# A change to a kernel

A Trainium2 kernel in raw Bass. Each change is traced through the code before it is run; then its result is given, and at the end why.

## The inputs

The reference program's inputs, by name, type and shape:

~~~text
x: float32 [4, 256, 128]
ctx_1024: float32 [4, 1601, 128]
L0_attn_wq: float32 [128, 128]
L0_attn_wk: float32 [128, 128]
L0_attn_wv: float32 [128, 128]
L0_attn_wo: float32 [128, 128]
L0_xattn_Wq: float32 [128, 128]
L0_xattn_Wk: float32 [128, 128]
L0_xattn_Wv: float32 [128, 128]
L0_xattn_Wo: float32 [128, 128]
L0_xattn_bq: float32 [128]
L0_xattn_bk: float32 [128]
L0_xattn_bv: float32 [128]
L0_xattn_bo: float32 [128]
L0_ffn_W1: float32 [512, 128]
L0_ffn_b1: float32 [512]
L0_ffn_W2: float32 [128, 512]
L0_ffn_b2: float32 [128]
L0_ffn_scale: float32 []
~~~

## The kernel

This version passes the check below. Parts that the changes do not touch are left out, as marked.

~~~python
from contextlib import ExitStack
import numpy as np
import concourse.bass as bass
from concourse import mybir
ALU = mybir.AluOpType
ACT = mybir.ActivationFunctionType
AX = mybir.AxisListType
F32 = mybir.dt.float32
BF16 = mybir.dt.bfloat16
P = 128
B = 4
S = 256
QT = S // P
D = 128
L = 1601
HA, DA = 2, 64
HX, DX = 16, 8
HF = 512
FJ = HF // P
EPS = 1e-5
UB = 4
KT_FULL = L // P
LAST = L - KT_FULL * P
KT = KT_FULL + 1
UNITS = B * UB
GU = 2 * KT
EB = 3
PB = 13
KC = 4
CW = (L + 3) // KC
LP = KC * CW
MU = 4 * QT * KC
NR = 4
K_PART = (0, 1, 2, 0, 1, 0)
Q_PART = (0, 0, 0, 1, 1, 2)
TERMS = len(K_PART)
RUNS = ((0, 3), (3, 5), (5, 6))
TR = TERMS * DX
MR = 3
KR = MR + TR
HALF = P // 2
VW = DX + 1
VQ = 4 * VW
TWO_ONES = np.array([0x3F803F80], np.uint32).view(np.float32)[0]
VPAD = KT * VQ + 32 - VW
W_COLS, C_COLS = {}, {}
def _columns(table, items):
    at = 0
    for name, width in items:
        table[name] = (at, at + width)
        at += width
    return at
W_N = _columns(W_COLS, [("Wk", D), ("bq", 1), ("bk", 1), ("bv", 1), ("bo", D), ("wq", D), ("wqs", D), ("wk", D), ("wks", D),
                        ("wv", D), ("wo", D), ("Wq", D), ("Wv", D),
                        ("Wo", D), ("W1", HF), ("W2", FJ * D), ("b1", FJ), ("b2", D), ("scale", 1)])
C_N = _columns(C_COLS, [("ident", P), ("pow", 2 * B), ("eps", QT), ("zero", 1),
                        ("cos", 2 * S), ("sin", 2 * S), ("mask", 3 * P),
                        ("select", 16), ("blocks", 4), ("ones", L), ("zeros", S)])
W_FIRST = W_COLS["Wv"][1]
C_FIRST = C_COLS["zero"][1]
C_HELD = C_COLS["blocks"][1]
def constants():
    c = np.zeros((P, C_N), np.float32)
    def put(name, v):
        a, b = C_COLS[name]
        c[:v.shape[0], a:b] = v.reshape(v.shape[0], b - a)
    put("ident", np.eye(P, dtype=np.float32))
    theta = np.exp(np.log(np.float32(10000.0)) * np.arange(DA // 2, dtype=np.float32) / np.float32(DA))
    angle = np.arange(S, dtype=np.float32)[None, :] * theta.astype(np.float32)[:, None]
    row = np.arange(P)
    scale = np.float32(DA ** -0.25)
    cos = np.cos(angle)[(row % DA) // 2] * scale
    sin = np.sin(angle)[(row % DA) // 2] * scale * np.where(row % 2, 1.0, -1.0)[:, None]
    put("cos", np.concatenate([cos, cos], 1).astype(np.float32))
    put("sin", np.concatenate([sin, sin], 1).astype(np.float32))
    causal = np.where(np.tril(np.ones((P, P), bool)), 0.0, -1e30).astype(np.float32)
    put("mask", np.concatenate([causal, np.zeros((P, P), np.float32), causal], 1))
    put("pow", np.full((P, 2 * B), -0.5, np.float32))
    put("eps", np.full((P, QT), EPS, np.float32))
    select = np.zeros((P, 4, 4), np.float32)
    for g, first in enumerate((1, 2, 9, 10)):
        for i in range(4):
            select[first + 2 * i, g, i] = 1.0
    put("select", select)
    put("blocks", np.eye(4, dtype=np.float32))
    put("ones", np.full((MR, L), TWO_ONES, np.float32))
    return c
SIDE = {
    (3, 0): [("ctx", 2)],
    (3, 1): [("prep", "ln1", 2)], (3, 3): [("post", "h0", -1), ("post", "h1", -1)], (3, 4): [("prep", "xT", 2)],
    (3, 7): [("prep", "qk", 2)], (3, 8): [("post", "out", -1)], (3, 9): [("prep", "qks", 2)],
    (0, 1): [("prep", "e0", 1), ("prep", "e1", 1)], (0, 4): [("prep", "soft", 1)], (0, 5): [("prep", "v", 1)],
    (0, 6): [("prep", "pn", 1), ("post", "OT", -1)], (0, 8): [("post", "Wo", -1)],
    (0, 9): [("prep", "K0", 1)], (0, 10): [("prep", "pT0", 1), ("prep", "pT1", 1)], (0, 11): [("prep", "K1", 1)],
    (0, 12): [("prep", "av", 1), ("post", "ln3", -1)],
    (1, 0): [("prep", "K2", 1)], (1, 1): [("prep", "wo", 1), ("post", "x3T", -1)], (1, 3): [("prep", "K3", 1)],
    (1, 4): [("prep", "ln2", 1), ("prep", "store0", 1)], (1, 6): [("prep", "x2T", 1)],
    (1, 8): [("prep", "q", 1), ("prep", "store1", 1)], (1, 9): [("prep", "split", 1)],
    (1, 11): [("post", "low", -1)],
    (2, 0): [("prep", "V0", 1)], (2, 3): [("prep", "V1", 1)], (2, 6): [("prep", "V2", 1)], (2, 8): [("prep", "V3", 1)],
    (2, 9): [("prep", "load", 1)],
}
SIDE_LAST = {
    (0, 6): [("post", "OT", -1)], (0, 8): [("post", "Wo", -1)], (0, 11): [("post", "ln3", -1)],
    (1, 0): [("post", "x3T", -1)], (1, 3): [("post", "low", -1)], (1, 10): [("post", "h0", -1), ("post", "h1", -1)],
    (2, 2): [("post", "out", -1)],
}
PREP_FIRST = ["ln1", "xT", "qk", "qks", "K0", "K1", "e0", "e1", "K2", "K3", "store0", "soft", "pn", "v", "pT0", "pT1",
              "av", "store1", "wo", "ln2", "x2T", "q", "split"]
PREP_SECOND = ["ln1", "xT", "qk", "qks"]
POST_LAST = ["OT", "Wo", "ln3", "x3T", "low0", "low1", "h0", "h1", "out"]
AHEAD = (14, 13, 7, 10)
AHEAD_FIRST = 6
COUNT = ((2, 1, 2, 2, 2, 2, 2, 2, 2, 2, 3, 2, 2), (3, 3, 2, 3, 2, 3, 3, 3, 3, 2, 2, 3, 3),
         (3, 3, 3, 3, 3, 3, 3, 3, 2, 2, 3, 2, 3), (3, 2, 2, 3, 3, 3, 2, 2, 3, 2, 2, 2, 2))
COUNT_FIRST = (3, 2, 3, 3, 2, 3, 3, 3, 2, 2, 2, 2, 3)
TURN_AT = (11, 11, 11, 10)
def ahead(v):
    return AHEAD_FIRST if v == 1 else AHEAD[v % UB]
def max_head(k):
    return 1 - k % 2
# ... lines 122 to 126 left out
    plan = []
# ... lines 128 to 131 left out
        for n, par in enumerate((first, 1 - first)):
# ... lines 133 to 148 left out
    assert not todo
    return plan
def start_plan():
    plan = [("prep", name, 0) for name in PREP_FIRST] + [("prep", name, 1) for name in PREP_SECOND]
    for i in range(4):
        plan += [("M", 0, k) for k in range(8 * i, 8 * i + 8)] + [("prep", f"V{i}", 0)]
    plan += [("prep", "load", 0), ("ctx", 1)] + [("M", 1, k) for k in range(4)] + [("mT", 0)]
    return plan + [("M", 1, k) for k in range(4, AHEAD_FIRST)]
START_PLAN = start_plan()
END_PLAN = ([("PV", UNITS - 1, KT - 2), ("PV", UNITS - 1, KT - 1), ("norm", UNITS - 1)] +
            [("post", name, B - 1) for name in POST_LAST])
PLAN = START_PLAN + [item for v in range(UNITS) for item in unit_plan(v)] + END_PLAN
ORDER = {item[1:3] + item[5:]: item[3] for item in PLAN if item[0] == "S"}
NO_SLOT = ("ln1", "ln2", "ln3", "soft", "store0", "store1", "split", "pn", "low", "load")
def ring_slots():
    slots = {}
    for item in PLAN:
        if item[0] in ("M", "mT", "norm", "prep", "post") and item[1] not in NO_SLOT:
            slots[item] = len(slots) % NR, len(slots) // NR
    return slots
RING = ring_slots()
def score_index(v, t, n):
    return GU * v + 2 * t + n
def decoder_kernel(nc, x, ctx_t, weights, consts, out):
    k_rows = nc.dram_tensor("k_rows", (B, TERMS, D, L), BF16, kind="Internal").ap()
    ffn_rows = nc.dram_tensor("ffn_rows", (B, 16, D), F32, kind="Internal").ap()
    q_rows = nc.dram_tensor("q_rows", (B, TERMS, D, S), BF16, kind="Internal").ap()
    with ExitStack() as ctx:
        def sb(name, shape, dt=F32):
            return ctx.enter_context(nc.sbuf_tensor(name, shape, dt))
        def sem(name):
            return ctx.enter_context(nc.semaphore(name))
        w_sb = sb("w_sb", [P, W_N])
        c_sb = sb("c_sb", [P, C_HELD])
        def W(name):
            return w_sb[:, W_COLS[name][0]:W_COLS[name][1]]
        def C(name, rows=P):
            return c_sb[0:rows, C_COLS[name][0]:C_COLS[name][1]]
        ident_bf = sb("ident_bf", [P, P], BF16)
        bq_scaled = sb("bq_scaled", [P, 1])
        x_all = sb("x_all", [P, B, QT, D])
        x1 = sb("x1", [P, QT, D])
        x1_bo = sb("x1_bo", [P, B, QT, D])
        stats1 = sb("stats1", [P, B * QT, 6])
        mv1 = sb("mv1", [P, B, QT, 2])
        var1 = sb("var1", [P, B * QT])
        rstd1 = sb("rstd1", [P, B, QT])
        stats2 = sb("stats2", [P, QT, 6])
        mv2 = sb("mv2", [P, QT, 2])
        var2 = sb("var2", [P, QT])
        rstd2 = sb("rstd2", [P, QT])
        stats3 = sb("stats3", [P, QT, 6])
        mv3 = sb("mv3", [P, QT, 2])
        var3 = sb("var3", [P, QT])
        rstd3 = sb("rstd3", [P, QT])
        xn1 = sb("xn1", [P, QT, D])
# ... lines 205 to 211 left out
        prob_self = sb("prob_self", [P, HA, 3 * P])
        prob_sum = sb("prob_sum", [P, QT, HA])
        prob_rsum = sb("prob_rsum", [P, QT, HA])
        prob_norm = sb("prob_norm", [P, HA, 3 * P])
        prob_self_t = sb("prob_self_t", [P, HA, 3 * P])
        attn_out_t = sb("attn_out_t", [P, S])
        xn2 = sb("xn2", [P, QT, D])
# ... lines 219 to 225 left out
        q_parts = sb("q_parts", [P, 3, S], BF16)
        v_aug = sb("v_aug", [P, UB, KT, 4, VW])
        k_unit = sb("k_unit", [P, UB, 2 * L], BF16)
        q_unit = sb("q_unit", [P, UB, 2, S], BF16)
# ... lines 230 to 239 left out
        x2 = sb("x2", [P, QT, D])
        x2_b2 = sb("x2_b2", [P, QT, D])
        xn3 = sb("xn3", [P, QT, D])
# ... lines 243 to 251 left out
        ring = [ctx.enter_context(nc.psum_tensor(f"ring{i}", [P, 512], F32)) for i in range(NR)]
        score = [ctx.enter_context(nc.psum_tensor(f"score{i}", [P, 512], F32)) for i in range(EB)]
        wsum = ctx.enter_context(nc.psum_tensor("wsum", [P, 512], F32))
# ... lines 255 to 257 left out
        tables_in = sem("tables_in")
# ... lines 259 to 263 left out
        filled = [sem(f"filled{i}") for i in range(NR)]
        drained = [sem(f"drained{i}") for i in range(NR)]
        stats1_set = sem("stats1_set")
        mv1_set = sem("mv1_set")
        var1_set = sem("var1_set")
        rstd1_set = sem("rstd1_set")
        ctx_in = sem("ctx_in")
        xn1_done = sem("xn1_done")
# ... lines 272 to 276 left out
        prsum_done = sem("prsum_done")
        norm_done = sem("norm_done")
# ... lines 279 to 281 left out
        rstd2_set = sem("rstd2_set")
        xn2_done = sem("xn2_done")
        q_split = sem("q_split")
        k_split = [sem("k_split0"), sem("k_split1")]
        keys_written = sem("keys_written")
        queries_written = sem("queries_written")
        unit_in = [sem(f"unit_in{u}") for u in range(UB)]
# ... lines 289 to 292 left out
        rstd3_set = sem("rstd3_set")
        xn3_done = sem("xn3_done")
# ... lines 295 to 309 left out
        def _(sp):
# ... lines 311 to 320 left out
            def wait_unit_free(b, u):
                if b:
                    sp.wait_ge(pv_done, KT * (UB * (b - 1) + u + 1))
            def load_keys(b, u):
                if u == 0:
                    sp.wait_ge(keys_written, 32 * len(RUNS) * (b + 1))
                wait_unit_free(b, u)
                for par in range(2):
                    at = 2 * DX * (2 * u + par)
                    sp.dma_start(k_unit[HALF * par + MR:HALF * par + KR, u, :],
                                 k_rows[b, :, at:at + 2 * DX, :].rearrange("t (d h) n -> t d (h n)", h=2))\
                        .then_inc(unit_in[u], 16)
            def load_queries(b, u):
                if u == 0:
                    sp.wait_ge(queries_written, 16 * len(RUNS) * (b + 1))
                for par in range(2):
                    at = 2 * DX * (2 * u + par)
                    sp.dma_start(q_unit[HALF * par + MR:HALF * par + KR, u, :, :].rearrange("p h n -> p (h n)"),
                                 q_rows[b, :, at:at + 2 * DX, :].rearrange("t (d h) n -> t d (h n)", h=2))\
                        .then_inc(unit_in[u], 16)
                    sp.dma_start(q_unit[HALF * par:HALF * par + MR, u, :, :].rearrange("p h n -> p (h n)").bitcast(F32),
                                 consts[0:MR, C_COLS["zeros"][0]:C_COLS["zeros"][1]]).then_inc(unit_in[u], 16)
            def load_values(b, u):
                if u == 0:
                    s, n = RING["prep", "V3", b]
                    sp.wait_ge(drained[s], n + 1)
                sp.dma_start(v_unit[:, u, 0:KT * VQ], v_aug[:, u, :, :, :].rearrange("p t j c -> p (t j c)"))\
                    .then_inc(values_in[u], 16)
            def load_unit(b, u):
                load_keys(b, u)
                load_queries(b, u)
                load_values(b, u)
            def load_rest(b):
                for u in range(1, UB):
                    load_keys(b, u)
                    load_queries(b, u)
            for item in PLAN:
# ... lines 358 to 360 left out
                    load_unit(b + 1, 2)
                    load_unit(b + 1, 3)
                elif kind == "ctx":
                    s, n = RING["prep", "V3", item[1] - 1]
                    sp.wait_ge(drained[s], n + 1)
                    sp.dma_start(ctx_sb[:, 0:L], ctx_t[item[1], :, :]).then_inc(ctx_in, 16)
                elif kind == "prep":
# ... lines 368 to 377 left out
                    elif name == "split":
                        sp.wait_ge(q_split, 4 * (b + 1))
                        for t0, t1 in RUNS:
                            sp.dma_start(q_rows[b, t0:t1, :, :].rearrange("t r n -> r t n"),
                                         q_parts[:, Q_PART[t0], :].unsqueeze(1).to_broadcast([P, t1 - t0, S]))\
                                .then_inc(queries_written, 16)
                        load_queries(b, 0)
                        if b == 0:
                            load_rest(b)
                    elif name == "load":
                        load_values(b, 0)
# ... lines 389 to 410 left out
        def _(pool):
            g = nc.gpsimd
            g.memset(ctx_sb[:, L:LP], 0.0)
            g.memset(v_aug[:, :, :, :, :].rearrange("p u t j c -> p (u t j c)"), 1.0)
            g.memset(v_unit[:, :, KT * VQ:VPAD], 0.0).then_inc(pads_set, 1)
            g.memset(y_out[:, :, :], 0.0).then_inc(y_free, 16)
            pool.wait_ge(consts_in, 16)
            pool.wait_ge(mv1_set, B * QT)
            g.tensor_scalar(var1[:, :], mv1[:, :, :, 1].rearrange("p b q -> p (b q)"), EPS, None, ALU.add)\
                .then_inc(var1_set, 1)
            pool.wait_ge(var1_set, 1)
            g.tensor_tensor(rstd1[:, :, :].rearrange("p b q -> p (b q)"), var1[:, :], C("pow"), ALU.pow)\
                .then_inc(rstd1_set, 1)
            pool.wait_ge(weights_in, 16)
            g.tensor_scalar(bq_scaled[:, :], W("bq"), DX ** -0.5, None, ALU.mult).then_inc(bq_set, 1)
            def first_part(to, src):
                return g.tensor_tensor(to, src, C("zero").to_broadcast([P, src.shape[1]]), ALU.add)
            for item in PLAN:
                kind = item[0]
                if kind == "M" and item[2] == MU - 1:
# ... lines 431 to 437 left out
                    g.tensor_tensor(max_rest[:, :], neg_max[:, v % 2, :], max_parts[:, :, 0], ALU.subtract)\
                        .then_inc(max_split, 1)
                    pool.wait_ge(max_split, 4 * v + 2)
                    first_part(max_parts[:, :, 1], max_rest[:, :]).then_inc(max_split, 1)
                    pool.wait_ge(max_split, 4 * v + 3)
                    g.tensor_tensor(max_parts[:, :, 2], max_rest[:, :], max_parts[:, :, 1], ALU.subtract)\
                        .then_inc(max_split, 1)
                elif kind == "prep":
                    name, b = item[1:]
                    if name == "K1" or name == "K3" and b:
                        h = int(name[1]) // 2
                        cols = slice(2 * CW * h, 2 * CW * (h + 1))
                        s, n = RING[item]
                        pool.wait_ge(drained[s], n + 1)
                        first_part(k_parts[:, 0, cols], k_full[:, cols]).then_inc(k_split[h], 1)
                        pool.wait_ge(k_split[h], 4 * b + 1)
                        g.tensor_tensor(k_rest[:, cols], k_full[:, cols], k_parts[:, 0, cols], ALU.subtract)\
                            .then_inc(k_split[h], 1)
# ... lines 456 to 460 left out
                    elif name == "wo":
                        pool.wait_ge(mv2_set, QT * (b + 1))
                        g.tensor_tensor(var2[:, :], mv2[:, :, 1], C("eps"), ALU.add).then_inc(var2_set, 1)
                        pool.wait_ge(var2_set, b + 1)
                        g.tensor_tensor(rstd2[:, :], var2[:, :], C("pow")[:, 0:QT], ALU.pow).then_inc(rstd2_set, 1)
                        g.tensor_tensor(x1_bo[:, b, :, :], x1[:, :, :],
                                        W("bo").unsqueeze(1).to_broadcast([P, QT, D]), ALU.add).then_inc(x1_bo_set, 1)
                    elif name == "split" and b:
                        s, n = RING["prep", "q", b]
                        pool.wait_ge(drained[s], n + 1)
                        first_part(q_parts[:, 0, :], q_full[:, :]).then_inc(q_split, 1)
                        pool.wait_ge(q_split, 4 * b + 1)
                        g.tensor_tensor(q_rest[:, :], q_full[:, :], q_parts[:, 0, :], ALU.subtract).then_inc(q_split, 1)
                        pool.wait_ge(q_split, 4 * b + 2)
                        first_part(q_parts[:, 1, :], q_rest[:, :]).then_inc(q_split, 1)
                        pool.wait_ge(q_split, 4 * b + 3)
                        g.tensor_tensor(q_parts[:, 2, :], q_rest[:, :], q_parts[:, 1, :], ALU.subtract)\
                            .then_inc(q_split, 1)
                    elif name == "pn":
                        pool.wait_ge(prsum_done, b + 1)
                        for q in range(QT):
                            cols = slice(0, P) if q == 0 else slice(P, 3 * P)
                            for h in range(HA):
                                last = g.tensor_scalar(prob_norm[:, h, cols], prob_self[:, h, cols],
                                                       prob_rsum[:, q, h:h + 1], None, ALU.mult)
                        last.then_inc(norm_done, 1)
                    elif name == "qks":
                        for part in ("qk", "qks"):
                            s, n = RING["prep", part, b]
                            pool.wait_ge(drained[s], n + 1)
                        g.tensor_tensor(qk_rot[:, :], rope_a[:, :], rope_b[:, :], ALU.add).then_inc(qk_done, 1)
                elif kind == "post" and item[1] == "Wo":
                    b = item[2]
                    pool.wait_ge(mv3_set, QT * (b + 1))
                    g.tensor_tensor(var3[:, :], mv3[:, :, 1], C("eps"), ALU.add).then_inc(var3_set, 1)
                    pool.wait_ge(var3_set, b + 1)
                    g.tensor_tensor(rstd3[:, :], var3[:, :], C("pow")[:, 0:QT], ALU.pow).then_inc(rstd3_set, 1)
                    g.tensor_tensor(x2_b2[:, :, :], x2[:, :, :],
                                    W("b2").unsqueeze(1).to_broadcast([P, QT, D]), ALU.add).then_inc(x2_b2_set, 1)
                elif kind == "post" and item[1] == "low":
                    b = item[2]
                    pool.wait_ge(even_in, 16 * (b + 1))
                    s, n = RING["post", "x3T", b]
                    pool.wait_ge(drained[s], n + 1)
                    for i in range(4):
                        g.tensor_scalar(w1_add[:, D * i:D * (i + 1)], even[:, i, :], xn3_t[:, 2 * i + 2:2 * i + 3],
# ... lines 507 to 512 left out
                    pool.wait_ge(add_done, 8 * b + 4)
                    g.tensor_tensor(w1_all[:, :], w1_add[:, :], W("W1"), ALU.add).then_inc(low_done, 1)
                    pool.wait_ge(add_done, 8 * b + 8)
                    g.tensor_tensor(w2_all[:, :], w2_add[:, :], W("W2"), ALU.add).then_inc(low_done, 1)
        @block.vector
        def _(dve):
            v_ = nc.vector
            dve.wait_ge(x_in, 16)
            for i in range(B * QT):
                v_.bn_stats(stats1[:, i, :], x_all[:, i // QT, i % QT, :]).then_inc(stats1_set, 1)
            for i in range(B * QT):
                dve.wait_ge(stats1_set, i + 1)
                v_.bn_aggr(mv1[:, i // QT, i % QT, :], stats1[:, i, :]).then_inc(mv1_set, 1)
            dve.wait_ge(consts_in, 16)
            v_.tensor_copy(ident_bf[:, :], C("ident")).then_inc(ident_set, 1)
            def take(item):
                s, n = RING[item]
                dve.wait_ge(filled[s], n + 1)
                return s, n
            def wait_drained(item):
                s, n = RING[item]
                dve.wait_ge(drained[s], n + 1)
            def maximum(item):
                v, k = item[1:]
                par = v % 2
                hp, q, c, head = k // (2 * QT * KC), k // (2 * KC) % QT, k // 2 % KC, max_head(k)
                s, n = take(item)
                v_.tensor_reduce(part_max[:, par, q, head, hp, c:c + 1], ring[s][:, 0:CW], AX.X, ALU.max)\
                    .then_inc(drained[s], 1)
                if k == MU - 1:
                    dve.wait_ge(drained[s], n + 1)
                    v_.tensor_reduce(neg_max[:, par, :],
                                     part_max[:, par, :, :, :, :].rearrange("p q a h c -> p (q a h) c"),
                                     AX.X, ALU.max, negate=True).then_inc(unit_max_done, 1)
            def norm(item):
                b, u = divmod(item[1], UB)
                s, n = take(item)
                got = ring[s][:, 0:S].rearrange("p (q j c) -> p q j c", q=QT, j=4)
                v_.reciprocal(unit_rsum[:, u % 2, :, :], got[:, :, :, DX]).then_inc(unit_rsum_done, 1)
                dve.wait_ge(unit_rsum_done, item[1] + 1)
                for q in range(QT):
                    last = v_.tensor_tensor(
                        x_ctx[:, q, 4 * DX * u:4 * DX * (u + 1)].rearrange("p (j c) -> p j c", j=4),
                        got[:, q, :, 0:DX], unit_rsum[:, u % 2, q, :].unsqueeze(2).to_broadcast([P, 4, DX]), ALU.mult)
                last.then_inc(drained[s], 1)
            def prep(item):
                name, nb = item[1:]
                if name == "ln1":
                    dve.wait_ge(rstd1_set, 1)
                    for q in range(QT):
                        last = v_.tensor_scalar(xn1[:, q, :], x_all[:, nb, q, :], mv1[:, nb, q, 0:1],
                                                rstd1[:, nb, q:q + 1], ALU.subtract, ALU.mult)
                    last.then_inc(xn1_done, 1)
                elif name == "qk":
                    dve.wait_ge(tables_in, 16)
# ... lines 568 to 595 left out
                elif name == "split" and nb == 0:
# ... lines 597 to 601 left out
                    v_.tensor_copy(q_parts[:, 1, :], q_rest[:, :]).then_inc(q_split, 1)
                    dve.wait_ge(q_split, 3)
                    v_.tensor_tensor(q_parts[:, 2, :], q_rest[:, :], q_parts[:, 1, :], ALU.subtract)\
                        .then_inc(q_split, 1)
                elif name == "pn":
                    dve.wait_ge(soft_done, nb + 1)
                    v_.reciprocal(prob_rsum[:, :, :], prob_sum[:, :, :]).then_inc(prsum_done, 1)
                elif name == "wo":
                    s, n = take(item)
                    v_.tensor_tensor(x1[:, :, :].rearrange("p q d -> p (q d)"), ring[s][:, 0:S],
                                     x_all[:, nb, :, :].rearrange("p q d -> p (q d)"), ALU.add)\
                        .then_inc(drained[s], 1)
                    dve.wait_ge(drained[s], n + 1)
                    for q in range(QT):
                        v_.bn_stats(stats2[:, q, :], x1[:, q, :]).then_inc(stats2_set, 1)
# ... lines 617 to 684 left out
        def _(act):
            a_ = nc.scalar
            def take(item):
                s, n = RING[item]
                act.wait_ge(filled[s], n + 1)
                return s, n
            def exponential(item):
                i = score_index(*item[1:4])
                rows = P if item[2] < KT_FULL else LAST
                if i >= PB:
                    act.wait_ge(pv_done, (i - PB) // 2 + 1)
                act.wait_ge(scores_ready, i + 1)
                a_.activation(probs[0:rows, i % PB, :], score[i % EB][0:rows, :], ACT.Exp)\
                    .then_inc(probs_done, 1)
            def unit_sums(v):
                act.wait_ge(pv_done, KT * (v + 1))
                a_.activation(unit_ctx[:, :], wsum[:, 0:S], ACT.Copy).then_inc(unit_ctx_done, 1)
            def max_rows(item):
                s, n = take(item)
                for par in range(2):
                    rows = slice(HALF * par, HALF * par + MR)
                    last = a_.activation(q_unit[rows, item[1] % UB, :, :].rearrange("p h n -> p (h n)"),
                                         ring[s][rows, 0:S].bitcast(BF16), ACT.Copy)
                last.then_inc(drained[s], 1)
            def prep(item):
                name, nb = item[1:]
                if name in ("xT", "av", "x2T"):
                    s, n = take(item)
                    to = {"xT": xn1_t, "av": attn_out_t, "x2T": xn2_t}[name]
                    a_.activation(to[:, :], ring[s][:, 0:S], ACT.Copy).then_inc(drained[s], 1)
                elif name == "v":
                    s, n = take(item)
                    a_.activation(v_self[:, :, :].rearrange("p q d -> p (q d)"), ring[s][:, 0:S], ACT.Copy)\
                        .then_inc(drained[s], 1)
                elif name == "soft":
                    act.wait_ge(rowmax_done, nb + 1)
                    for q in range(QT):
                        cols = slice(0, P) if q == 0 else slice(P, 3 * P)
                        for h in range(HA):
                            last = a_.activation(prob_self[:, h, cols], energy[:, h, cols], ACT.Exp,
                                                 bias=neg_rowmax[:, q, h:h + 1], accum_out=prob_sum[:, q, h:h + 1])
                    last.then_inc(soft_done, 1)
                elif name in ("pT0", "pT1"):
                    s, n = take(item)
                    a_.activation(prob_self_t[:, int(name[2]), :], ring[s][:, 0:3 * P], ACT.Copy)\
                        .then_inc(drained[s], 1)
                elif name in ("K0", "K1", "K2", "K3"):
                    c = int(name[1])
                    s, n = take(item)
                    a_.activation(k_full[:, CW * c:CW * (c + 1)], ring[s][:, 0:CW], ACT.Identity, bias=W("bk"))\
                        .then_inc(drained[s], 1)
                elif name in ("V0", "V1", "V2", "V3"):
                    if name == "V0":
                        act.wait_ge(pads_set, 1)
                        if nb:
                            for u in range(UB):
                                act.wait_ge(values_in[u], 16 * nb)
                    t0 = 4 * int(name[1])
                    tn = min(4, KT_FULL - t0)
                    s, n = take(item)
                    for quad in range(UB if tn else 0):
                        last = a_.activation(v_aug[:, quad, t0:t0 + tn, :, 0:DX],
                                             ring[s][:, :].rearrange("p (t u j c) -> p u t j c", u=UB, j=4, c=DX)
                                             [:, quad, 0:tn, :, :], ACT.Copy)
                    if t0 + 4 > KT_FULL:
                        last = a_.activation(v_aug[0:LAST, :, KT_FULL, :, 0:DX],
                                             ring[s][0:LAST, D * tn:D * (tn + 1)]
                                             .rearrange("p (u j c) -> p u j c", u=UB, j=4), ACT.Copy)
                    last.then_inc(drained[s], 1)
                elif name == "q":
                    act.wait_ge(bq_set, 1)
                    s, n = take(item)
                    a_.activation(q_full[:, :], ring[s][:, 0:S], ACT.Identity, bias=bq_scaled[:, :],
                                  scale=DX ** -0.5).then_inc(drained[s], 1)
            def post(item):
                name, pb = item[1:]
                if name == "OT":
# ... lines 762 to 785 left out
        def _(pe):
# ... lines 787 to 790 left out
            def take(item, after=()):
                s, n = RING[item]
                for name in after:
                    slot, m = RING[item[0], name, item[2]]
                    if slot != s:
                        pe.wait_ge(drained[slot], m + 1)
                if n:
                    pe.wait_ge(drained[s], n)
                return s
# ... lines 800 to 826 left out
            def maximum(item):
                v, k = item[1:]
                u = v % UB
                hp, q, c, head = k // (2 * QT * KC), k // (2 * KC) % QT, k // 2 % KC, max_head(k)
                if k == 0:
                    pe.wait_ge(unit_in[u], 96 * (v // UB + 1))
                    if v < UB:
                        pe.wait_ge(ones_in, 32)
                s = take(item)
                rows = slice(HALF * head, HALF * head + KR)
# ... lines 837 to 839 left out
            def turn_max(item):
                pe.wait_ge(max_split, 4 * (item[1] + 1))
                s = take(item)
                for par in range(2):
                    for hp in range(2):
                        for q in range(QT):
                            at = S * hp + P * q
                            last = turn(ring[s][HALF * par:HALF * par + MR, :].bitcast(BF16)[:, at:at + P],
                                        max_parts[:, 4 * q + 2 * par + hp, :], ident_bf[:, :])
                last.then_inc(filled[s], 1)
            def norm(item):
                pe.wait_ge(unit_ctx_done, item[1] + 1)
                s = take(item)
                for q in range(QT):
                    last = turn(ring[s][:, P * q:P * (q + 1)], unit_ctx[:, P * q:P * (q + 1)], C("ident"))
                last.then_inc(filled[s], 1)
            def turn_tokens(item, src, after=()):
                s = take(item, after)
                for q in range(QT):
                    last = turn(ring[s][:, P * q:P * (q + 1)], src[:, q, :], C("ident"))
                last.then_inc(filled[s], 1)
            def prep(item):
# ... lines 862 to 913 left out
                elif name in ("K0", "K1", "K2", "K3"):
                    pe.wait_ge(ctx_in, 16 * (nb + 1))
                    pe.wait_ge(pads_set, 1)
                    s = take(item)
                    at = CW * int(name[1])
                    mm(ring[s][:, 0:CW], W("Wk"), ctx_sb[:, at:at + CW], start=True, stop=True)\
                        .then_inc(filled[s], 1)
                elif name in ("V0", "V1", "V2", "V3"):
                    s = take(item)
                    t0 = 4 * int(name[1])
                    for t in range(t0, min(t0 + 4, KT)):
                        keys = P if t < KT_FULL else LAST
                        last = mm(ring[s][0:keys, D * (t - t0):D * (t - t0 + 1)],
                                  ctx_sb[:, P * t:P * t + keys], W("Wv"), start=True, stop=True)
                    last.then_inc(filled[s], 1)
            def post(item):
                name, pb = item[1:]
                if name == "OT":
# ... lines 932 to 984 left out
def kernel(**inputs):
# ... lines 986 to 989 left out
    order = np.arange(D).reshape(UB, 2, 2, DX).transpose(0, 2, 3, 1).reshape(D)
# ... lines 991 to 1009 left out
    args = [nc.dram_tensor(name, v.shape, mybir.dt.from_np(v.dtype), kind="ExternalInput").ap()
            for name, v in arrays.items()]
    out = nc.dram_tensor("out", (B, S, D), F32, kind="ExternalOutput").ap()
# ... lines 1013 to 1016 left out
~~~

## The check

Each version is built for the chip and then run in the instruction-level simulator with its race detector on. The run must end, and the outputs must be finite and agree with the reference within bounds. A version can fail by a data race, a semaphore race, a deadlock, NaN or inf, wrong values, a read of memory that it has not written, or a refusal by the build. The simulator fills memory that was never written with NaN and refuses most reads of bytes that still belong to an earlier tile.

## Change 1, to the kernel above

~~~diff
--- before.py
+++ after.py
@@ -55,10 +55,10 @@
                         ("Wo", D), ("W1", HF), ("W2", FJ * D), ("b1", FJ), ("b2", D), ("scale", 1)])
 C_N = _columns(C_COLS, [("ident", P), ("pow", 2 * B), ("eps", QT), ("zero", 1),
                         ("cos", 2 * S), ("sin", 2 * S), ("mask", 3 * P),
-                        ("select", 16), ("blocks", 4), ("ones", L), ("zeros", S)])
+                        ("select", 16), ("blocks", 4), ("pick", 3 * P), ("ones", L), ("zeros", S)])
 W_FIRST = W_COLS["Wv"][1]
 C_FIRST = C_COLS["zero"][1]
-C_HELD = C_COLS["blocks"][1]
+C_HELD = C_COLS["pick"][1]
 def constants():
     c = np.zeros((P, C_N), np.float32)
     def put(name, v):
@@ -83,6 +83,13 @@
             select[first + 2 * i, g, i] = 1.0
     put("select", select)
     put("blocks", np.eye(4, dtype=np.float32))
+    pick = np.zeros((P, 2, 3, P), np.uint16)
+    for hp in range(2):
+        for par in range(2):
+            for t, part in enumerate(Q_PART):
+                for d in range(DX):
+                    pick[2 * DX * par + 2 * d + hp, hp, part, HALF * par + MR + DX * t + d] = 0x3F80
+    put("pick", pick.view(np.float32))
     put("ones", np.full((MR, L), TWO_ONES, np.float32))
     return c
 SIDE = {
@@ -92,22 +99,22 @@
     (0, 1): [("prep", "e0", 1), ("prep", "e1", 1)], (0, 4): [("prep", "soft", 1)], (0, 5): [("prep", "v", 1)],
     (0, 6): [("prep", "pn", 1), ("post", "OT", -1)], (0, 8): [("post", "Wo", -1)],
     (0, 9): [("prep", "K0", 1)], (0, 10): [("prep", "pT0", 1), ("prep", "pT1", 1)], (0, 11): [("prep", "K1", 1)],
-    (0, 12): [("prep", "av", 1), ("post", "ln3", -1)],
+    (0, 12): [("prep", "av", 1)],
     (1, 0): [("prep", "K2", 1)], (1, 1): [("prep", "wo", 1), ("post", "x3T", -1)], (1, 3): [("prep", "K3", 1)],
-    (1, 4): [("prep", "ln2", 1), ("prep", "store0", 1)], (1, 6): [("prep", "x2T", 1)],
+    (1, 4): [("prep", "store0", 1)], (1, 6): [("prep", "x2T", 1)],
     (1, 8): [("prep", "q", 1), ("prep", "store1", 1)], (1, 9): [("prep", "split", 1)],
     (1, 11): [("post", "low", -1)],
     (2, 0): [("prep", "V0", 1)], (2, 3): [("prep", "V1", 1)], (2, 6): [("prep", "V2", 1)], (2, 8): [("prep", "V3", 1)],
     (2, 9): [("prep", "load", 1)],
 }
 SIDE_LAST = {
-    (0, 6): [("post", "OT", -1)], (0, 8): [("post", "Wo", -1)], (0, 11): [("post", "ln3", -1)],
+    (0, 6): [("post", "OT", -1)], (0, 8): [("post", "Wo", -1)],
     (1, 0): [("post", "x3T", -1)], (1, 3): [("post", "low", -1)], (1, 10): [("post", "h0", -1), ("post", "h1", -1)],
     (2, 2): [("post", "out", -1)],
 }
-PREP_FIRST = ["ln1", "xT", "qk", "qks", "K0", "K1", "e0", "e1", "K2", "K3", "store0", "soft", "pn", "v", "pT0", "pT1",
-              "av", "store1", "wo", "ln2", "x2T", "q", "split"]
-PREP_SECOND = ["ln1", "xT", "qk", "qks"]
+FIRST = [("ln1", 0), ("ln1", 1), ("xT", 0), ("qk", 0), ("qks", 0), ("K0", 0), ("K1", 0), ("e0", 0), ("e1", 0), ("soft", 0),
+         ("pn", 0), ("K2", 0), ("K3", 0), ("store0", 0), ("xT", 1), ("qk", 1), ("pT0", 0), ("pT1", 0), ("v", 0), ("av", 0),
+         ("store1", 0), ("wo", 0), ("ln2", 0), ("x2T", 0), ("q", 0), ("split", 0), ("qks", 1), ("pick", 0)]
 POST_LAST = ["OT", "Wo", "ln3", "x3T", "low0", "low1", "h0", "h1", "out"]
 AHEAD = (14, 13, 7, 10)
 AHEAD_FIRST = 6
@@ -149,11 +156,11 @@
     assert not todo
     return plan
 def start_plan():
-    plan = [("prep", name, 0) for name in PREP_FIRST] + [("prep", name, 1) for name in PREP_SECOND]
-    for i in range(4):
-        plan += [("M", 0, k) for k in range(8 * i, 8 * i + 8)] + [("prep", f"V{i}", 0)]
-    plan += [("prep", "load", 0), ("ctx", 1)] + [("M", 1, k) for k in range(4)] + [("mT", 0)]
-    return plan + [("M", 1, k) for k in range(4, AHEAD_FIRST)]
+    plan = [("prep", *what) for what in FIRST]
+    for i in range(7):
+        plan += [("M", 0, k) for k in range(4 * i, 4 * i + 4)] + [("prep", f"U{i}", 0)]
+    plan += [("M", 0, k) for k in range(28, MU)] + [("prep", "load", 0), ("ctx", 1)]
+    return plan + [("M", 1, k) for k in range(4)] + [("mT", 0)] + [("M", 1, k) for k in range(4, AHEAD_FIRST)]
 START_PLAN = start_plan()
 END_PLAN = ([("PV", UNITS - 1, KT - 2), ("PV", UNITS - 1, KT - 1), ("norm", UNITS - 1)] +
             [("post", name, B - 1) for name in POST_LAST])
@@ -167,6 +174,12 @@
             slots[item] = len(slots) % NR, len(slots) // NR
     return slots
 RING = ring_slots()
+def last_values(b):
+    return ("prep", "V3" if b else "U6", b)
+def value_tiles(name):
+    width = 4 if name[0] == "V" else 2
+    t0 = width * int(name[1])
+    return t0, min(width, KT_FULL - t0), t0 + width > KT_FULL
 def score_index(v, t, n):
     return GU * v + 2 * t + n
 def decoder_kernel(nc, x, ctx_t, weights, consts, out):
@@ -342,7 +355,7 @@
                                  consts[0:MR, C_COLS["zeros"][0]:C_COLS["zeros"][1]]).then_inc(unit_in[u], 16)
             def load_values(b, u):
                 if u == 0:
-                    s, n = RING["prep", "V3", b]
+                    s, n = RING[last_values(b)]
                     sp.wait_ge(drained[s], n + 1)
                 sp.dma_start(v_unit[:, u, 0:KT * VQ], v_aug[:, u, :, :, :].rearrange("p t j c -> p (t j c)"))\
                     .then_inc(values_in[u], 16)
@@ -361,7 +374,7 @@
                     load_unit(b + 1, 2)
                     load_unit(b + 1, 3)
                 elif kind == "ctx":
-                    s, n = RING["prep", "V3", item[1] - 1]
+                    s, n = RING[last_values(item[1] - 1)]
                     sp.wait_ge(drained[s], n + 1)
                     sp.dma_start(ctx_sb[:, 0:L], ctx_t[item[1], :, :]).then_inc(ctx_in, 16)
                 elif kind == "prep":
@@ -381,8 +394,9 @@
                             sp.dma_start(q_rows[b, t0:t1, :, :].rearrange("t r n -> r t n"),
                                          q_parts[:, Q_PART[t0], :].unsqueeze(1).to_broadcast([P, t1 - t0, S]))\
                                 .then_inc(queries_written, 16)
-                        load_queries(b, 0)
-                        if b == 0:
+                        if b:
+                            load_queries(b, 0)
+                        else:
                             load_rest(b)
                     elif name == "load":
                         load_values(b, 0)
@@ -415,12 +429,13 @@
             g.memset(v_unit[:, :, KT * VQ:VPAD], 0.0).then_inc(pads_set, 1)
             g.memset(y_out[:, :, :], 0.0).then_inc(y_free, 16)
             pool.wait_ge(consts_in, 16)
-            pool.wait_ge(mv1_set, B * QT)
-            g.tensor_scalar(var1[:, :], mv1[:, :, :, 1].rearrange("p b q -> p (b q)"), EPS, None, ALU.add)\
-                .then_inc(var1_set, 1)
-            pool.wait_ge(var1_set, 1)
-            g.tensor_tensor(rstd1[:, :, :].rearrange("p b q -> p (b q)"), var1[:, :], C("pow"), ALU.pow)\
-                .then_inc(rstd1_set, 1)
+            for i, (t0, t1) in enumerate(((0, QT), (QT, B * QT))):
+                pool.wait_ge(mv1_set, t1)
+                g.tensor_scalar(var1[:, t0:t1], mv1[:, :, :, 1].rearrange("p b q -> p (b q)")[:, t0:t1], EPS, None, ALU.add)\
+                    .then_inc(var1_set, 1)
+                pool.wait_ge(var1_set, i + 1)
+                g.tensor_tensor(rstd1[:, :, :].rearrange("p b q -> p (b q)")[:, t0:t1], var1[:, t0:t1],
+                                C("pow")[:, t0:t1], ALU.pow).then_inc(rstd1_set, 1)
             pool.wait_ge(weights_in, 16)
             g.tensor_scalar(bq_scaled[:, :], W("bq"), DX ** -0.5, None, ALU.mult).then_inc(bq_set, 1)
             def first_part(to, src):
@@ -444,7 +459,15 @@
                         .then_inc(max_split, 1)
                 elif kind == "prep":
                     name, b = item[1:]
-                    if name == "K1" or name == "K3" and b:
+                    if name == "ln1" and b:
+                        s, n = RING["prep", "xT", b - 1]
+                        pool.wait_ge(filled[s], n + 1)
+                        pool.wait_ge(rstd1_set, 2)
+                        for q in range(QT):
+                            last = g.tensor_scalar(xn1[:, q, :], x_all[:, b, q, :], mv1[:, b, q, 0:1],
+                                                   rstd1[:, b, q:q + 1], ALU.subtract, ALU.mult)
+                        last.then_inc(xn1_done, 1)
+                    elif name == "K1" or name == "K3" and b:
                         h = int(name[1]) // 2
                         cols = slice(2 * CW * h, 2 * CW * (h + 1))
                         s, n = RING[item]
@@ -463,6 +486,12 @@
                         g.tensor_tensor(var2[:, :], mv2[:, :, 1], C("eps"), ALU.add).then_inc(var2_set, 1)
                         pool.wait_ge(var2_set, b + 1)
                         g.tensor_tensor(rstd2[:, :], var2[:, :], C("pow")[:, 0:QT], ALU.pow).then_inc(rstd2_set, 1)
+                        if b:
+                            pool.wait_ge(rstd2_set, b + 1)
+                            for q in range(QT):
+                                last = g.tensor_scalar(xn2[:, q, :], x1[:, q, :], mv2[:, q, 0:1], rstd2[:, q:q + 1],
+                                                       ALU.subtract, ALU.mult)
+                            last.then_inc(xn2_done, 1)
                         g.tensor_tensor(x1_bo[:, b, :, :], x1[:, :, :],
                                         W("bo").unsqueeze(1).to_broadcast([P, QT, D]), ALU.add).then_inc(x1_bo_set, 1)
                     elif name == "split" and b:
@@ -476,7 +505,7 @@
                         pool.wait_ge(q_split, 4 * b + 3)
                         g.tensor_tensor(q_parts[:, 2, :], q_rest[:, :], q_parts[:, 1, :], ALU.subtract)\
                             .then_inc(q_split, 1)
-                    elif name == "pn":
+                    elif name == "pn" and b:
                         pool.wait_ge(prsum_done, b + 1)
                         for q in range(QT):
                             cols = slice(0, P) if q == 0 else slice(P, 3 * P)
@@ -495,6 +524,12 @@
                     g.tensor_tensor(var3[:, :], mv3[:, :, 1], C("eps"), ALU.add).then_inc(var3_set, 1)
                     pool.wait_ge(var3_set, b + 1)
                     g.tensor_tensor(rstd3[:, :], var3[:, :], C("pow")[:, 0:QT], ALU.pow).then_inc(rstd3_set, 1)
+                    if b < B - 1:
+                        pool.wait_ge(rstd3_set, b + 1)
+                        for q in range(QT):
+                            last = g.tensor_scalar(xn3[:, q, :], x2[:, q, :], mv3[:, q, 0:1], rstd3[:, q:q + 1],
+                                                   ALU.subtract, ALU.mult)
+                        last.then_inc(xn3_done, 1)
                     g.tensor_tensor(x2_b2[:, :, :], x2[:, :, :],
                                     W("b2").unsqueeze(1).to_broadcast([P, QT, D]), ALU.add).then_inc(x2_b2_set, 1)
                 elif kind == "post" and item[1] == "low":
@@ -518,11 +553,12 @@
         def _(dve):
             v_ = nc.vector
             dve.wait_ge(x_in, 16)
-            for i in range(B * QT):
-                v_.bn_stats(stats1[:, i, :], x_all[:, i // QT, i % QT, :]).then_inc(stats1_set, 1)
-            for i in range(B * QT):
-                dve.wait_ge(stats1_set, i + 1)
-                v_.bn_aggr(mv1[:, i // QT, i % QT, :], stats1[:, i, :]).then_inc(mv1_set, 1)
+            for tiles in (range(QT), range(QT, B * QT)):
+                for i in tiles:
+                    v_.bn_stats(stats1[:, i, :], x_all[:, i // QT, i % QT, :]).then_inc(stats1_set, 1)
+                for i in tiles:
+                    dve.wait_ge(stats1_set, i + 1)
+                    v_.bn_aggr(mv1[:, i // QT, i % QT, :], stats1[:, i, :]).then_inc(mv1_set, 1)
             dve.wait_ge(consts_in, 16)
             v_.tensor_copy(ident_bf[:, :], C("ident")).then_inc(ident_set, 1)
             def take(item):
@@ -557,7 +593,7 @@
                 last.then_inc(drained[s], 1)
             def prep(item):
                 name, nb = item[1:]
-                if name == "ln1":
+                if name == "ln1" and nb == 0:
                     dve.wait_ge(rstd1_set, 1)
                     for q in range(QT):
                         last = v_.tensor_scalar(xn1[:, q, :], x_all[:, nb, q, :], mv1[:, nb, q, 0:1],
@@ -606,6 +642,14 @@
                 elif name == "pn":
                     dve.wait_ge(soft_done, nb + 1)
                     v_.reciprocal(prob_rsum[:, :, :], prob_sum[:, :, :]).then_inc(prsum_done, 1)
+                    if nb == 0:
+                        dve.wait_ge(prsum_done, 1)
+                        for q in range(QT):
+                            cols = slice(0, P) if q == 0 else slice(P, 3 * P)
+                            for h in range(HA):
+                                last = v_.tensor_scalar(prob_norm[:, h, cols], prob_self[:, h, cols],
+                                                        prob_rsum[:, q, h:h + 1], None, ALU.mult)
+                        last.then_inc(norm_done, 1)
                 elif name == "wo":
                     s, n = take(item)
                     v_.tensor_tensor(x1[:, :, :].rearrange("p q d -> p (q d)"), ring[s][:, 0:S],
@@ -733,24 +777,27 @@
                     s, n = take(item)
                     a_.activation(k_full[:, CW * c:CW * (c + 1)], ring[s][:, 0:CW], ACT.Identity, bias=W("bk"))\
                         .then_inc(drained[s], 1)
-                elif name in ("V0", "V1", "V2", "V3"):
-                    if name == "V0":
+                elif name[0] in "UV":
+                    if name[1] == "0":
                         act.wait_ge(pads_set, 1)
                         if nb:
                             for u in range(UB):
                                 act.wait_ge(values_in[u], 16 * nb)
-                    t0 = 4 * int(name[1])
-                    tn = min(4, KT_FULL - t0)
+                    t0, tn, short = value_tiles(name)
                     s, n = take(item)
                     for quad in range(UB if tn else 0):
                         last = a_.activation(v_aug[:, quad, t0:t0 + tn, :, 0:DX],
                                              ring[s][:, :].rearrange("p (t u j c) -> p u t j c", u=UB, j=4, c=DX)
                                              [:, quad, 0:tn, :, :], ACT.Copy)
-                    if t0 + 4 > KT_FULL:
+                    if short:
                         last = a_.activation(v_aug[0:LAST, :, KT_FULL, :, 0:DX],
                                              ring[s][0:LAST, D * tn:D * (tn + 1)]
                                              .rearrange("p (u j c) -> p u j c", u=UB, j=4), ACT.Copy)
                     last.then_inc(drained[s], 1)
+                elif name == "pick":
+                    s, n = take(item)
+                    a_.activation(q_unit[:, 0, :, :].rearrange("p h n -> p (h n)"), ring[s][:, :], ACT.Copy)\
+                        .then_inc(drained[s], 1)
                 elif name == "q":
                     act.wait_ge(bq_set, 1)
                     s, n = take(item)
@@ -829,7 +876,10 @@
                 u = v % UB
                 hp, q, c, head = k // (2 * QT * KC), k // (2 * KC) % QT, k // 2 % KC, max_head(k)
                 if k == 0:
-                    pe.wait_ge(unit_in[u], 96 * (v // UB + 1))
+                    pe.wait_ge(unit_in[u], 96 * (v // UB + 1) - (64 if u == 0 else 0))
+                    if v == 0:
+                        s, n = RING["prep", "pick", 0]
+                        pe.wait_ge(drained[s], n + 1)
                     if v < UB:
                         pe.wait_ge(ones_in, 32)
                 s = take(item)
@@ -918,10 +968,20 @@
                     at = CW * int(name[1])
                     mm(ring[s][:, 0:CW], W("Wk"), ctx_sb[:, at:at + CW], start=True, stop=True)\
                         .then_inc(filled[s], 1)
-                elif name in ("V0", "V1", "V2", "V3"):
+                elif name == "pick":
+                    pe.wait_ge(q_split, 4)
+                    pe.wait_ge(tables_in, 16)
                     s = take(item)
-                    t0 = 4 * int(name[1])
-                    for t in range(t0, min(t0 + 4, KT)):
+                    pick = C("pick").bitcast(BF16).rearrange("p (h t r) -> p h t r", h=2, t=3)
+                    for hp in range(2):
+                        for part in range(3):
+                            last = mm(ring[s][:, S * hp:S * (hp + 1)], pick[:, hp, part, :], q_parts[:, part, :],
+                                      start=part == 0, stop=part == 2)
+                    last.then_inc(filled[s], 1)
+                elif name[0] in "UV":
+                    s = take(item)
+                    t0, tn, short = value_tiles(name)
+                    for t in range(t0, t0 + tn + short):
                         keys = P if t < KT_FULL else LAST
                         last = mm(ring[s][0:keys, D * (t - t0):D * (t - t0 + 1)],
                                   ctx_sb[:, P * t:P * t + keys], W("Wv"), start=True, stop=True)
~~~

### Trace

1. The hunks in the diff's order.
 - Constants: `pick`, 384 fp32 columns, joins `c_sb` through `C_HELD`.
 - Plan: `ln3` and batch 1 `ln2` leave the side tables; `FIRST` replaces `PREP_FIRST`/`PREP_SECOND`; batch 0 values become `U0`..`U6`, interleaved with `M` of unit 0.
 - Helpers: `last_values`, `value_tiles`.
 - SP: value and `ctx` waits use `last_values`; `split` of batch 0 skips `load_queries(b, 0)`.
 - Pool: `rstd1` in two pieces; `ln1` for b>0, `xn2` for b>0, `xn3` for b<3; `pn` only for b>0.
 - DVE: statistics in two groups; `ln1` and `pn` of batch 0.
 - ACT: `U`/`V` copies, `pick` copy into `q_unit[:, 0]`.
 - PE: `unit_in` threshold, `pick` matmuls, `U`/`V` matmuls.

2. Is the `pick` table the right size and content? The array (128, 2, 3, 128) of uint16 is 1536 bytes per row, which is 384 fp32 = 3·P. The row index `2 * DX * par + 2 * d + hp` reaches 16+14+1 = 31. The column `HALF * par + MR + DX * t + d` reaches 64+3+40+7 = 114. For unit 0 the former DMA read rows `16 * par` onward as `(d h)` and put term t, d, h at partition 64·par+3+8t+d, half h. The table selects the same row with `part = Q_PART[t]`. Agreement holds.

3. Are the `pick` matmuls legal and exact? Operands are bf16 [128,128] and [128,256]; output is fp32 columns 0:256, then 256:512, one 2 KiB bank. The second half's `start` clears the written bits of the whole bank, as the Trainium skill's PSUM page states, but the first half's three matmuls are already finished and its data stays. Each output row selects at most one bf16 value, so the ACT copy to bf16 loses nothing. Unselected rows get 0, including the `MR` rows formerly zeroed by DMA. The source wait is `pe.wait_ge(q_split, 4)`. The table wait is `tables_in`; which columns that load covers is left out.

4. Do the unit 0 counts fit? Batch 0 brings only two key DMAs, 32, and the new threshold for v=0 is 96−64 = 32. For v=4 it is 192−64 = 128 = 32+96. Units 1 to 3 still get 32+64 = 96. The query side of v=0 is closed by the wait on `drained` of `pick`. The call of `load_keys(0, 0)` lies in left-out lines.

5. Do the value tiles cover 13 tiles? KT_FULL = 12, LAST = 65. `U0`: t0=0, tn=2, short False. `U3`: t0=6, tn=2. `U5`: t0=10, tn=2, 12>12 False. `U6`: t0=12, tn=0, short True, so PE runs tile 12 only with 65 keys. `V2`: t0=8, tn=4, False; `V3`: tile 12. The `M` indices run 0..27 in sevens of four, then 28..31. Complete, and `last_values` names the true last tile.

6. What did the removed call carry? `load_queries(b, u)` opens with `if u == 0: sp.wait_ge(queries_written, 16 * len(RUNS) * (b + 1))`. In the old `split` branch of batch 0 the order was three writes of `q_rows`, `load_queries(0, 0)` with its wait for 48, then `load_rest(0)`. Now the order is three writes, then `load_rest(0)` at once.

7. Does `load_rest` wait elsewhere? It runs u = 1, 2, 3. `load_keys(0, 1)`: u is not 0, and `wait_unit_free` does nothing at b=0; it issues two DMAs. `load_queries(0, 1)`: u is not 0, so no wait; it issues a read of `q_rows[0, :, 32:48, :]` and then of `q_rows[0, :, 48:64, :]`. The writers are `q_rows[b, t0:t1, :, :]` over all 128 rows, for terms 0:3, 3:5, 5:6. The same DRAM bytes are written and read.

8. Could the shared SP queue order them? The Trainium skill's DMA page states that two DMAs through the same engine are not ordered and that a dependent DMA needs a wait on the first's completion semaphore. The two key loads between them contain no wait in batch 0. The whole `split` branch and both helpers are printed, so no left-out line can intervene. The read of unit 1 queries races with the write, on every schedule. Reading early would also bring unwritten `q_rows` bytes.

9. Are more orders lost? Batch 1's Pool `split` overwrites `q_parts` after waiting only on `drained` of `q`. The store DMAs of batch 0 read `q_parts`, and the 48 that showed them finished is no longer awaited before the unit loads. Whether other unseen waits cover this is unclear.

10. Is the new `FIRST` order sound for `xn1_t`? ACT writes `xn1_t[:, :]` for `("xT", 1)`, and `("v", 0)` now follows it. If PE's `v` reads `xn1_t`, batch 0 would take batch 1's tokens; the `v` lines of PE are left out, so this stays a suspicion.

11. Pool's new work. `ln1` of batch 1 waits `filled` of `xT` 0, so PE has read `xn1`; `rstd1_set` 2 covers its scalars. `xn2` waits `rstd2_set` b+1, and `mv2_set` follows DVE's take of `wo`, which PE fills after `x2T` of the previous batch. `xn3` waits its own `rstd3_set`. DVE's `pn` waits `prsum_done` 1 before using the reciprocal. Statistics 0..1 reach `mv1_set` 2 before Pool's first piece, and 8 before the second. No deadlock shows here.

12. Ranking. The certain fault is the unsynchronised `q_rows` write and read of batch 0, units 1 to 3, met during the start plan. The possible stale `xn1_t` would show only in the final values. The expected outcome is a reported data race on DRAM.

Verdict before the run: it fails with a data race (chance of passing: 4 in 100).

### Result

The version failed with a data race.

~~~text
RaceCondition: Single-core race (core 0)
READ(q_rows) without proper synchronization with prior op WRITE(q_rows) that updates queries_written to 16, but this READ only waited on queries_written >= 0. Both are SDMA packets (numbered per (queue, engine) ring, over the whole run, in the order their producers registered them): prior is packets on HWDGE queue of SP (qSPDynamicHW) engines 0,1,2,3,4,5,6,7,8,9,10,11,12,13,14,15 (#15 on engine 0); current is packets on HWDGE queue of SP (qSPDynamicHW) engines 0,1,2,3,4,5 (#20 on engine 0): the two DMAs spray these bytes over their engines differently (or the simulator does not know which engi [cut]
Prior Instruction I-71 :  SP DMACopy wait:S[q_split]>=4 out=[dt.bfloat16@q_rows_set:[[256, 128], [32768, 3], [1, 256]]] in=[dt.bfloat16@q_parts_set:[[768, 128], [0, 3], [1, 256]]] queue=qSPDynamicHW mode=Copy oob_is_err=True cce_op=AluOpType.bypass single_packet=False ant_dge_precooked=True  update:S[queries_written]+=16
Current Instruction I-76 :  SP DMACopy out=[dt.bfloat16@q_unit_set+6656:[[2048, 48], [1, 1], [1, 512]]] in=[dt.bfloat16@q_rows_set+8192:[[32768, 6], [512, 8], [1, 512]]] queue=qSPDynamicHW mode=Copy oob_is_err=True cce_op=AluOpType.bypass single_packet=False ant_dge_precooked=False  update:S[unit_in1]+=16
~~~

## Trying a fix

Steps 6 to 8 found it: I-71 writes `q_rows`, I-76 reads it from +8192, row 32, into `q_unit` +6656, unit 1, awaiting `queries_written` 0. A repair needs 48 before `load_rest(0)`. Step 10's likely `xn1_t` overwrite is mended by moving `("v", 0)` before `("xT", 1)`.

~~~diff
--- before.py
+++ after.py
@@ -114,5 +114,5 @@
 }
 FIRST = [("ln1", 0), ("ln1", 1), ("xT", 0), ("qk", 0), ("qks", 0), ("K0", 0), ("K1", 0), ("e0", 0), ("e1", 0), ("soft", 0),
-         ("pn", 0), ("K2", 0), ("K3", 0), ("store0", 0), ("xT", 1), ("qk", 1), ("pT0", 0), ("pT1", 0), ("v", 0), ("av", 0),
+         ("pn", 0), ("K2", 0), ("K3", 0), ("store0", 0), ("v", 0), ("xT", 1), ("qk", 1), ("pT0", 0), ("pT1", 0), ("av", 0),
          ("store1", 0), ("wo", 0), ("ln2", 0), ("x2T", 0), ("q", 0), ("split", 0), ("qks", 1), ("pick", 0)]
 POST_LAST = ["OT", "Wo", "ln3", "x3T", "low0", "low1", "h0", "h1", "out"]
@@ -398,4 +398,5 @@
                             load_queries(b, 0)
                         else:
+                            sp.wait_ge(queries_written, 16 * len(RUNS) * (b + 1))
                             load_rest(b)
                     elif name == "load":
~~~

Three store DMAs add 48 to `queries_written`, so the wait is met by work already issued and every unit 1 to 3 query read follows all three writes. It also restores the proof that `q_parts` was read. The moved `v` item changes slots in `RING`, but all printed users look them up and follow one plan, so a deadlock is unlikely. The remaining risk is in left-out lines, chiefly other buffers touched by the new `FIRST` order. Chance of passing: 80 in 100.

The patched version passed the check.

The run confirms that the patched version passes; it was not run on a chip. The wait cures the `q_rows` race and the change stays. "A repair needs 48 before `load_rest(0)`" is too strict: 48 is needed before unit 1's query loads, so the wait could stand in `load_queries`; here unit 1's key loads stand behind it too. Moving `("v", 0)` rests on left-out lines, and no run tested it alone.

## Why change 1 failed

The rule is the Trainium skill's DMA page: a shared queue does not order a DMA's read behind another's write; the completion semaphore does. Before the change these reads were protected only by a wait inside the call in front of them: `load_queries(0, 0)` waited for 48 under `if u == 0:`, and `load_rest(0)` followed it on the same SP sequencer. A chip could therefore load stale query parts (not run).

The trace in hindsight. The verdict before the run was right. Steps 6 to 8 decided it and hold. Step 1's "batch 1 `ln2`" is too narrow: the 1 in `("prep", "ln2", 1)` reads as an offset to the next batch, like the -1 of the `post` items, and Pool's `if b:` takes over `xn2` for every later batch. Step 4 left `load_keys(0, 0)` unseen. Step 11 leaned on left-out lines where `mv2_set` is raised.

Step 10 rested on the unseen PE lines of `v`. No result settles it: the first run stopped at the DMA race, and the patched version already has `("v", 0)` ahead of `("xT", 1)`. A real overwrite of `xn1_t` is likely, but no run tested the old order behind a cured race. The lost wait behind step 9's doubt is back in the patched version: SP again waits for 48 before the loads of units 1 to 3.

To carry over. When a change skips a call for one case, list the waits inside that call and check whether any later work relied on them; even on one DMA queue, issue order does not make a read see an earlier write.
